# A change to a kernel

A Trainium2 kernel in Tile for eight cores. Each change is traced through the code before it is run; then its result is given, and at the end why.

## The inputs

From the reference program:

~~~python
kernel_name = 'mk_cond_seq_d2_seqx_r4_787b85'
~~~

The reference program's inputs, by name, type and shape, before any split over the cores:

~~~text
x: bfloat16 [2, 1024, 288]
cond_1152: bfloat16 [2, 288]
L0_cond_W_qkv: bfloat16 [288, 864]
L0_cond_b_qkv: bfloat16 [864]
L0_cond_W_proj: bfloat16 [288, 288]
L0_cond_b_proj: bfloat16 [288]
L0_cond_W_fc1: bfloat16 [288, 1152]
L0_cond_b_fc1: bfloat16 [1152]
L0_cond_W_fc2: bfloat16 [1152, 288]
L0_cond_b_fc2: bfloat16 [288]
L0_cond_W_ada: bfloat16 [288, 1728]
L0_cond_b_ada: bfloat16 [1728]
L1_cond_w_adaln: bfloat16 [288, 1728]
L1_cond_b_adaln: bfloat16 [1728]
L1_cond_w_qkv: bfloat16 [288, 864]
L1_cond_b_qkv: bfloat16 [864]
L1_cond_w_proj: bfloat16 [288, 288]
L1_cond_b_proj: bfloat16 [288]
L1_cond_w_gate: bfloat16 [288, 4]
L1_cond_w1: bfloat16 [4, 288, 1152]
L1_cond_b1: bfloat16 [4, 1152]
L1_cond_w2: bfloat16 [4, 1152, 288]
L1_cond_b2: bfloat16 [4, 288]
~~~

## The kernel

This version passes the check below.

~~~python
import concourse.bass as bass
import concourse.tile as tile
from concourse import mybir
from concourse.libnrt import PhysicalAddress, logical_to_physical_core_id
from concourse.masks import make_identity
F32 = mybir.dt.float32
F16 = mybir.dt.float16
BF16 = mybir.dt.bfloat16
ACTF = mybir.ActivationFunctionType
OP = mybir.AluOpType
AX = mybir.AxisListType
PSUM = bass.MemoryType.PSUM
SHIFT = 30.0
DEN_MIN, DEN_MAX = 1e-28, 1e30
QS = 18 ** -0.5
KV_V = 512
KV_W = 512 + 304
GELU = ACTF.Gelu_apprx_tanh
GELU_C = 0.7978845608028654
def input_shard_spec():
    return {"x": ("core_a", ("core_b", "hbm"), None), "cond_1152": ("core_a", None)}
def chip_peers(arm):
    node = arm.node_id_4
    base = arm.logical % 128 - arm.logical % 8
    addr = [PhysicalAddress.from_phys(logical_to_physical_core_id(base + r, node, trn_type="TRN2"))
            for r in range(8)]
    return arm.logical % 8, addr
def kk(k):
    return 97 if k == 2 else 96
def kernel(tc, ins, outs):
    nc = tc.nc
    with tc.tile_pool(name="w", bufs=1) as W, tc.tile_pool(name="act", bufs=1) as A, \
            tc.tile_pool(name="tmp", bufs=3) as T, \
            tc.tile_pool(name="ps_s", bufs=2, space=PSUM) as PS, \
            tc.tile_pool(name="ps_o", bufs=1, space=PSUM) as PO, \
            tc.tile_pool(name="ps_m", bufs=2, space=PSUM) as PM:
        with tc.manual_schedule(engines={mybir.EngineType.PE, mybir.EngineType.Activation, mybir.EngineType.DVE,
                                        mybir.EngineType.Pool}):
            Kernel(tc, nc, ins, outs[0], W, A, T, PS, PO, PM).run()
class Kernel:
    def __init__(self, tc, nc, ins, out, W, A, T, PS, PO, PM):
        self.tc, self.nc, self.ins, self.out = tc, nc, ins, out
        self.W, self.A, self.T, self.PS, self.PO, self.PM = W, A, T, PS, PO, PM
        self.gate_dep = None
        self.last_gelu = None
    def mps(self, dt=F32, n=512):
        return self.PM.tile([128, n], dt, name="ps_m", tag="m")
    def order(self, later, earlier, sync=False):
        self.tc.add_manual_dep(
            later.ins, earlier.ins.name,
            mybir.DependencyInfo(mybir.DependencyClass.Sync if sync else mybir.DependencyClass.NoSync,
                                 mybir.DependencyReason.DATA), reason="order")
    def dma(self, eng, out, in_):
        d = eng.dma_start(out=out, in_=in_)
        if self.gate_dep is not None:
            self.order(d, self.gate_dep, sync=True)
        return d
    def load_aug(self, eng, name, w, b, n, tag=None):
        t = self.W.tile([97, 3, n], BF16, name=name, tag=tag or name)
        self.dma(eng, t[0:96, :, :], w.rearrange("(k p) n -> p k n", p=96))
        self.dma(eng, t[96:97, 2, :], b)
        return t
    def load_qkv(self, l, w, b, engs):
        wr = w.rearrange("(k p) n -> p k n", p=96)
        with self.nc.allow_non_contiguous_dma(reason="16 short runs per bias row"):
            for i in range(2):
                self.dma(engs[1], self.wqk[l][96:97, 2, i, :, :].rearrange("p q (h d) -> p (q h) d", d=32)[:, :, 0:18],
                         b[None, 288 * i:288 * (i + 1)].rearrange("o (h d) -> o h d", d=18))
        self.dma(engs[0], self.qkv_w[l][0:96, :, 0:576], wr[:, :, 0:576])
        self.dma(engs[0], self.qkv_w[l][0:96, :, 576:864], wr[:, :, 576:864])
        self.dma(engs[1], self.qkv_w[l][96:97, 2, 576:864], b[None, 576:864])
    def clear_qk(self, l, eng):
        w = self.wqk[l]
        eng.memset(w[96:97, 2], 0.0)
        for i, v in enumerate((-SHIFT / QS, 1.0)):
            eng.memset(w[96:97, 2, i, :, :].rearrange("p q (h d) -> p (q h) d", d=32)[:, :, 18:19], v)
        eng.memset(w[0:96], 0.0)
    def pad_qk(self, l, engs, parts=(0, 1)):
        w, src = self.wqk[l], self.qkv_w[l]
        for n, (i, q) in enumerate((i, q) for i in parts for q in range(4)):
            engs[n % len(engs)].tensor_copy(
                w[0:96, :, i, q, :].rearrange("p k (h d) -> p k h d", d=32)[:, :, :, 0:18],
                src[0:96, :, i * 288 + q * 72:i * 288 + (q + 1) * 72].rearrange("p k (h d) -> p k h d", d=18))
    def act_set_exp(self):
        p = self.nc.scalar.preload_act_table_set("exp_and_others")
        if self.last_gelu is not None:
            self.order(p, self.last_gelu)
    def ln_stats(self, src):
        nc, T = self.nc, self.T
        st = T.tile([128, 6], F32, name="st", tag="st")
        mv = T.tile([128, 2], F32, name="mv", tag="mv")
        rs = T.tile([128, 1], F32, name="rs", tag="rs")
        nc.vector.bn_stats(st[:], src)
        nc.vector.bn_aggr(mv[:], st[:])
        nc.vector.tensor_scalar(rs[:], mv[:, 1:2], 1e-6, None, OP.add)
        nc.gpsimd.tensor_tensor(rs[:], rs[:], self.mhalf[:], OP.pow)
        return mv, rs
    def ln_stats2(self, x):
        nc, T = self.nc, self.T
        st = T.tile([128, 2, 6], F32, name="st2", tag="st2", bufs=1)
        mv = T.tile([128, 2, 2], F32, name="mv2", tag="mv2", bufs=1)
        rs = T.tile([128, 2], F32, name="rs2", tag="rs2", bufs=1)
        for t in range(2):
            nc.vector.bn_stats(st[:, t, :], x[:, t, :])
        for t in range(2):
            nc.vector.bn_aggr(mv[:, t, :], st[:, t, :])
        nc.vector.tensor_scalar(rs[:], mv[:, :, 1], 1e-6, None, OP.add)
        nc.gpsimd.tensor_tensor(rs[:], rs[:], self.mhalf[:].to_broadcast([128, 2]), OP.pow)
        return [(mv[:, t, :], rs[:, t:t + 1]) for t in range(2)]
    def ln_apply(self, src, xh, mr):
        return self.nc.vector.tensor_scalar(xh, src, mr[0][:, 0:1], mr[1][:], OP.subtract, OP.mult)
    def transposes(self, xh):
        ps = self.PM.tile([96, 3, 128], F16, name="ps_t", tag="m")
        for c in range(3):
            self.nc.tensor.transpose(ps[:, c, :], xh[:, c * 96:(c + 1) * 96], self.ident[:])
        return ps
    def modulate(self, ps, hT, ss, o, act_help):
        nc = self.nc
        for c in range(3):
            if act_help:
                nc.scalar.activation(hT[0:96, c, :], ps[:, c, :], ACTF.Identity,
                                     bias=ss[:, o + c:o + c + 1], scale=ss[:, o + 3 + c:o + 4 + c])
            else:
                nc.vector.tensor_scalar(hT[0:96, c, :], ps[:, c, :],
                                        ss[:, o + 3 + c:o + 4 + c], ss[:, o + c:o + c + 1], OP.mult, OP.add)
    def warm(self, n, pool=None, tag=None):
        ps = pool.tile([128, 512], F32, name="warm", tag=tag) if pool else self.mps()
        for _ in range(n):
            self.nc.tensor.matmul(ps[:], lhsT=self.zero[:, 0:128], rhs=self.zero[:], start=True, stop=True)
    def new_hT(self, name):
        t = self.A.tile([97, 3, 128], F16, name=name)
        self.nc.gpsimd.memset(t[96:97, 2, :], 1.0)
        return t
    def ada_cols(self, l, o, first=False):
        nc = self.nc
        w = self.ada_w[l]
        ss = self.ss[l]
        ps = self.PS.tile([128, 1024], F32, name="s_ps", tag="s") if first else self.mps()
        for jj in range(2):
            j = jj + o // 2
            for c in range(3):
                for k in range(3):
                    nc.tensor.matmul(ps[0:96, jj * 3 + c:jj * 3 + c + 1],
                                     lhsT=w[0:kk(k), k, j * 288 + c * 96:j * 288 + c * 96 + 96],
                                     rhs=self.sc[0:kk(k), k:k + 1], start=(k == 0), stop=(k == 2))
        nc.vector.tensor_copy(ss[:, o:o + 3], ps[0:96, 0:3])
        nc.vector.tensor_scalar(ss[:, o + 3:o + 6], ps[0:96, 3:6], 1.0, None, OP.add)
    def ada_gate(self, l, j, dt=F32):
        nc = self.nc
        ps = self.mps()
        for k in range(3):
            nc.tensor.matmul(ps[:, 0:288], lhsT=self.scb[0:kk(k), k, :],
                             rhs=self.ada_w[l][0:kk(k), k, j * 288:(j + 1) * 288], start=(k == 0), stop=(k == 2))
        gt = self.W.tile([128, 288], dt, name="g%d_%d" % (l, j), tag="g%d%d" % (l, j))
        nc.vector.tensor_copy(gt[:], ps[:, 0:288])
        return gt
    def k_proj(self, l, t, hT, engs, pool=None, tag=None):
        nc = self.nc
        for p, e in enumerate(engs):
            n = 4 // len(engs)
            ps = pool.tile([128, 512], F32, name="k_ps", tag=tag) if pool else self.mps()
            for i in range(n):
                for k in range(3):
                    nc.tensor.matmul(ps[:, i * 128:(i + 1) * 128], lhsT=self.wqk[l][0:kk(k), k, 1, n * p + i, :],
                                     rhs=hT[0:kk(k), k, :], start=(k == 0 and i == 0), stop=(k == 2),
                                     skip_group_check=True)
            dst = self.kv[l][t][0][:, p * n * 128:(p + 1) * n * 128]
            if e is nc.scalar:
                nc.scalar.copy(dst, ps[:, 0:128 * n])
            else:
                nc.vector.tensor_copy(dst, ps[:, 0:128 * n])
    def v_proj(self, l, t, hT):
        nc = self.nc
        ps = self.mps()
        for k in range(3):
            nc.tensor.matmul(ps[:, 0:288], lhsT=hT[0:kk(k), k, :], rhs=self.qkv_w[l][0:kk(k), k, 576:864],
                             start=(k == 0), stop=(k == 2))
        nc.vector.tensor_copy(self.kv[l][t][0][:, KV_V:].rearrange("p (h d) -> p h d", d=19)[:, :, 0:18],
                              ps[:, 0:288].rearrange("p (h d) -> p h d", d=18))
    def q_proj(self, l, t, hT, act, wide=False):
        nc = self.nc
        for p in range(2):
            ps = self.PS.tile([128, 1024], F32, name="q_ps", tag="s") if wide else self.mps()
            for i in range(2):
                for k in range(3):
                    nc.tensor.matmul(ps[:, i * 128:(i + 1) * 128], lhsT=self.wqk[l][0:kk(k), k, 0, 2 * p + i, :],
                                     rhs=hT[0:kk(k), k, :], start=(k == 0 and i == 0), stop=(k == 2),
                                     skip_group_check=True)
            for j in range(4):
                r = slice(32 * j, 32 * j + 32)
                dst, src = self.qm[t][r, j, 2 * p:2 * p + 2, :], ps[r, 0:256].rearrange("p (q n) -> p q n", n=128)
                if p in act:
                    nc.scalar.copy(dst, src)
                else:
                    nc.vector.tensor_copy(dst, src)
    def exchange(self, l, ts):
        tc = self.tc
        recv = [self.kv[l][t][j] for j in range(1, 4) for t in ts]
        with tc.collective(replica_groups=[list(range(8))], shared_outs=[t[:] for t in recv], sems=4) as cc:
            passed = cc.remote_sem_update_broadcast(cc.sems[3]).ins
            for arm in tc.SwitchCoreId([mybir.EngineType.Pool], n=512):
                r, addr = chip_peers(arm)
                for j in range(1, 4):
                    pa = addr[r - r % 4 + (r - j) % 4]
                    for t in ts:
                        cc.remote_dma(self.kv[l][t][j][:], self.kv[l][t][0][:], remote_sem=cc.sems[j - 1],
                                      pid=pa.pnc, routing_id=pa.rid, dma_engine_mask=0xffff)
            for j in range(1, 4):
                cc.wait_inc(cc.sems[j - 1], 16 * len(ts), acquire=[self.kv[l][t][j][:] for t in ts])
            cc.wait_inc(cc.sems[3], passed.remote_sem_inc(), acquire=[self.kv[l][ts[-1]][3][:]])
    def S(self, u):
        nc = self.nc
        l, qt, halves = self.units[u]
        sp = self.PS.tile([128, 2, 512], F32, name="s_ps", tag="s")
        for i, (q, (j, kt)) in enumerate(halves):
            nc.tensor.matmul(sp[:, i, :], lhsT=self.kv[l][kt][j][:, q * 128:(q + 1) * 128],
                             rhs=self.qm[qt][:, :, q, :], start=True, stop=True)
        pt = self.T.tile([128, 2, 512], BF16, name="pt", tag="pt", bufs=3)
        nc.scalar.activation(pt[:], sp[:], ACTF.Exp, scale=QS)
        self.pts[u] = pt
    def PV(self, u):
        nc = self.nc
        l, qt, halves = self.units[u]
        pt = self.pts.pop(u)
        n = self.seen.get((l, qt), 0)
        if n == 0:
            self.o_ps[l, qt] = self.PO.tile([128, 512], F32, name="o_ps%d" % qt, tag="o%d" % qt)
        o = self.o_ps[l, qt]
        last = None
        for i, (q, (j, kt)) in enumerate(halves):
            for jh in range(4):
                h = 4 * q + jh
                last = nc.tensor.matmul(
                    o[:, h * 19:(h + 1) * 19], lhsT=pt[:, i, jh * 128:(jh + 1) * 128],
                    rhs=self.kv[l][kt][j][:, KV_V + h * 19:KV_V + (h + 1) * 19],
                    start=(n == 0 and jh == 0 and i == 0), stop=(n == 15), skip_group_check=True)
        self.seen[l, qt] = n + 1
        return last
    def range_check(self, l, t):
        nc, T = self.nc, self.T
        den = self.o_ps[l, t][:, 0:304].rearrange("p (h d) -> p h d", d=19)[:, :, 18]
        low = T.tile([128, 16], F32, name="low", tag="low", bufs=2)
        good = T.tile([128, 16], F32, name="good", tag="good", bufs=2)
        cnt = T.tile([128, 1], F16, name="cntg", tag="cntg", bufs=2)
        nc.vector.tensor_scalar(low[:], den, DEN_MIN, None, OP.is_ge)
        nc.vector.scalar_tensor_tensor(good[:], den, DEN_MAX, low[:], OP.is_le, OP.mult)
        with nc.allow_low_precision(reason="a count of at most 16 is exact in fp16"):
            nc.vector.tensor_reduce(cnt[:], good[:], AX.X, OP.add)
        return cnt
    def range_flag(self, cnt):
        nc = self.nc
        ps = self.mps()
        nc.tensor.matmul(ps[:, 0:1], lhsT=self.ones[:], rhs=cnt[:], start=True, stop=True)
        flag = self.T.tile([1, 1], mybir.dt.int32, name="flag", tag="flag", bufs=2)
        nc.vector.tensor_scalar(flag[:], ps[0:1, 0:1], 2047.5, None, OP.is_lt)
        return flag
    def true_max_attention(self, l, t):
        tc, nc, T = self.tc, self.nc, self.T
        o = self.o_ps[l, t]
        sp = self.PS.tile([128, 8, 128], F32, name="s_ps", tag="s")
        pT = self.PM.tile([128, 1024], BF16, name="ps_t", tag="m")
        buf = T.tile([128, 36 * 128], BF16, name="hmall", tag="hmall", bufs=2)
        mx = T.tile([128, 2], F32, name="mx", tag="mx", bufs=1)
        pf, pf2 = buf[:, 0:1024], buf[:, 1024:2048]
        qmf = self.qm[t][:].rearrange("p j q n -> p (j q n)")
        pe, dve, act = self.sems[l, t]
        with tc.tile_critical(name="true_max_%d_%d" % (l, t), sync_engine=mybir.EngineType.PE, no_gpsimd_drain=True):
            E = mybir.EngineType
            engs = [E.PE, E.DVE, E.Activation]
            nc.tensor.matmul(o[:, 0:304], lhsT=self.zero[:, 0:128], rhs=self.zero[:, 0:304],
                             start=True, stop=True, skip_group_check=True)
            with nc.Fori(0, 4, engines=engs) as q, nc.Fori(0, 4, engines=engs) as jh:
                n = q * 4 + jh
                nc.tensor.wait_ge(act, n)
                for i in range(8):
                    mm = nc.tensor.matmul(sp[:, i, :], lhsT=qmf[:, bass.ds((jh * 4 + q) * 128, 128)],
                                          rhs=self.kv[l][i % 2][i // 2][:, bass.ds(q * 128, 128)],
                                          start=(i % 4 == 0), stop=True, skip_group_check=True)
                mm.then_inc(pe, 1)
                nc.vector.wait_ge(pe, n * 3 + 1)
                nc.vector.tensor_reduce(mx[:, 0:1], sp[:], AX.XY, OP.max).then_inc(dve, 1)
                nc.vector.wait_ge(dve, n * 3 + 1)
                nc.vector.tensor_scalar(mx[:, 1:2], mx[:, 0:1], -QS, None, OP.mult).then_inc(dve, 1)
                nc.scalar.wait_ge(dve, n * 3 + 2)
                nc.scalar.activation(pf, sp[:].rearrange("p i n -> p (i n)"), ACTF.Exp, bias=mx[:, 1:2],
                                     scale=QS).then_inc(act, 1)
                nc.tensor.wait_ge(act, n + 1)
                for i in range(8):
                    mm = nc.tensor.transpose(pT[:, i * 128:(i + 1) * 128], pf[:, i * 128:(i + 1) * 128],
                                             self.ident_b[:])
                mm.then_inc(pe, 1)
                nc.vector.wait_ge(pe, n * 3 + 2)
                nc.vector.tensor_copy(pf2, pT[:]).then_inc(dve, 1)
                nc.tensor.wait_ge(dve, n * 3 + 3)
                for i in range(8):
                    mm = nc.tensor.matmul(o[:, bass.ds(n * 19, 19)], lhsT=pf2[:, i * 128:(i + 1) * 128],
                                          rhs=self.kv[l][i % 2][i // 2][:, bass.ds(n * 19 + KV_V, 19)],
                                          start=False, stop=(i == 7), skip_group_check=True)
                mm.then_inc(pe, 1)
    def attn_out(self, l, t, xres, xo, wp):
        nc = self.nc
        osb = self.T.tile([128, 288], F16, name="osb", tag="osb", bufs=2)
        rec = self.T.tile([128, 16], F32, name="rec", tag="rec")
        oT = self.oT[l][t]
        def normalize():
            ov = self.o_ps[l, t][:, 0:304].rearrange("p (h d) -> p h d", d=19)
            nc.vector.reciprocal(rec[:], ov[:, :, 18])
            nc.vector.tensor_tensor(osb[:].rearrange("p (h d) -> p h d", d=18), ov[:, :, 0:18],
                                    rec[:, :, None].to_broadcast([128, 16, 18]), OP.mult)
        def o_transpose():
            ps = self.PM.tile([72, 4, 128], F16, name="ps_t", tag="m")
            for c in range(4):
                nc.tensor.transpose(ps[:, c, :], osb[:, c * 72:(c + 1) * 72], self.ident[:])
            nc.vector.tensor_copy(oT[0:72, :, :], ps[:])
        def project():
            ps = self.mps()
            for c in range(4):
                n = 73 if c == 3 else 72
                nc.tensor.matmul(ps[:, 0:288], lhsT=oT[0:n, c, :], rhs=wp()[0:n, c, :], start=(c == 0), stop=(c == 3))
            nc.vector.tensor_tensor(xo[:], ps[:, 0:288], xres, OP.add)
        normalize()
        cnt = self.range_check(l, t)
        yield "norm", 1
        o_transpose()
        flag = self.range_flag(cnt)
        yield "oT", 1
        project()
        E = mybir.EngineType
        bad = nc.values_load(flag[:], engines=[E.PE, E.Activation, E.DVE])
        with self.tc.If(bad > 0):
            self.true_max_attention(l, t)
            normalize()
            o_transpose()
            project()
    def norm_T(self, src, hT, ss, o, gap, label, act_help=False, gap0=0):
        xh = self.T.tile([128, 288], F16, name="xh", tag="xh", bufs=2)
        mr = self.ln_stats(src)
        yield label, gap0
        self.ln_apply(src, xh[:], mr)
        yield label + "A", gap
        self.modulate(self.transposes(xh[:]), hT, ss, o, act_help)
        yield label + "T", 1
    def fc1_group(self, ps, w1, chunks, hT):
        nc = self.nc
        for i, c in enumerate(chunks):
            for k in range(3):
                nc.tensor.matmul(ps[:, i * 128:(i + 1) * 128], lhsT=w1[0:kk(k), k, c * 128:(c + 1) * 128],
                                 rhs=hT[0:kk(k), k, :], start=(k == 0 and i % 4 == 0), stop=(k == 2),
                                 skip_group_check=True)
    def fc2(self, w2, b2, hm, ps):
        nc = self.nc
        nc.tensor.matmul(ps[:, 0:288], lhsT=self.ones[:], rhs=b2[:], start=True, stop=False)
        for c in range(9):
            nc.tensor.matmul(ps[:, 0:288], lhsT=hm[:, c, :], rhs=w2[:, c, :], start=False, stop=(c == 8))
    def chain0(self, t):
        nc, A, T = self.nc, self.A, self.T
        x2 = A.tile([128, 288], F32, name="x2_%d" % t)
        yield from self.attn_out(0, t, self.xt[:, t, :], x2, lambda: self.G["wp0"])
        h2T = self.new_hT("h2T0_%d" % t)
        yield from self.norm_T(x2[:], h2T, self.ss[0], 6, 1, "proj")
        full = T.tile([128, 36, 128], F16, name="hmall", tag="hmall", bufs=2)
        hm = full[:, 0:9, :]
        if t == 0:
            v = full[:, 9:27, :].rearrange("p c n -> p (c n)").bitcast(F32).rearrange("p (c n) -> p c n", n=128)
            th = full[:, 27:36, :]
            for g in range(3):
                r = slice(3 * g, 3 * g + 3)
                ps = self.mps()
                self.fc1_group(ps, self.fc1, range(3 * g, 3 * g + 3), h2T)
                nc.vector.tensor_scalar(hm[:, r, :], ps[:, 0:384].rearrange("p (c n) -> p c n", n=128), 0.5, None,
                                        OP.mult)
                nc.vector.scalar_tensor_tensor(v[:, r, :], hm[:, r, :], 4 * 0.044715, hm[:, r, :], OP.mult, OP.mult)
                nc.vector.scalar_tensor_tensor(v[:, r, :], v[:, r, :], 1.0, hm[:, r, :], OP.add, OP.mult)
                yield "fc1%d" % g, 1
            for g in range(3):
                r = slice(3 * g, 3 * g + 3)
                nc.scalar.activation(th[:, r, :], v[:, r, :], ACTF.Tanh, scale=2 * GELU_C)
                yield "tanh%d" % g, 1
                nc.vector.scalar_tensor_tensor(hm[:, r, :], th[:, r, :], 1.0, hm[:, r, :], OP.add, OP.mult)
        else:
            for g in range(3):
                ps = self.mps()
                self.fc1_group(ps, self.fc1, range(3 * g, 3 * g + 3), h2T)
                self.last_gelu = nc.scalar.activation(hm[:, 3 * g:3 * g + 3, :],
                                                      ps[:, 0:384].rearrange("p (c n) -> p c n", n=128), GELU)
            self.act_set_exp()
        yield "gelu", 1
        ps = self.mps()
        self.fc2(self.w2g, self.b2g, hm, ps)
        x3 = A.tile([128, 288], F32, name="x3_%d" % t)
        nc.vector.tensor_tensor(x3[:], ps[:, 0:288], x2[:], OP.add)
        self.x3[t] = x3
        hT = self.new_hT("hT1_%d" % t)
        yield from self.norm_T(x3[:], hT, self.ss[1], 0, 1, "fc2")
        self.k_proj(1, t, hT, [nc.vector, nc.scalar])
        yield "k", 1
        self.v_proj(1, t, hT)
        self.exchange(1, [t])
        yield "v", 1
        self.q_proj(1, t, hT, (1,) if t else (0, 1))
        yield "q", 1
    def gating(self, hT):
        nc, T = self.nc, self.T
        lg = T.tile([128, 4], F32, name="lg", tag="lg")
        ps = self.mps()
        for k in range(3):
            nc.tensor.matmul(ps[:, 0:4], lhsT=hT[0:96, k, :], rhs=self.L1["gate"][:, k, :],
                             start=(k == 0), stop=(k == 2))
        nc.vector.tensor_copy(lg[:], ps[:, 0:4])
        cnt = T.tile([128, 4], F32, name="cnt", tag="cnt")
        cmp = T.tile([128, 4, 4], F32, name="cmp", tag="cmp")
        for j in range(4):
            lj = lg[:, j:j + 1]
            if j > 0:
                nc.vector.tensor_tensor(cmp[:, j, 0:j], lj.to_broadcast([128, j]), lg[:, 0:j], OP.is_gt)
            nc.vector.tensor_tensor(cmp[:, j, j:4], lj.to_broadcast([128, 4 - j]), lg[:, j:4], OP.is_ge)
        nc.vector.tensor_reduce(cnt[:], cmp[:].rearrange("p j e -> p e j"), AX.X, OP.add)
        sel = T.tile([128, 4], F32, name="sel", tag="sel")
        nc.vector.tensor_scalar(sel[:], cnt[:], 2.5, None, OP.is_lt)
        sl = T.tile([128, 4], F32, name="sl", tag="sl")
        nc.vector.tensor_tensor(sl[:], sel[:], lg[:], OP.mult)
        sm = T.tile([128, 1], F32, name="sm", tag="sm")
        nc.vector.tensor_reduce(sm[:], sl[:], AX.X, OP.add)
        d = T.tile([128, 4], F32, name="d", tag="d")
        nc.vector.tensor_scalar(d[:], lg[:], 2.0, sm[:], OP.mult, OP.subtract)
        nc.scalar.activation(d[:], d[:], ACTF.Tanh, scale=0.5)
        nc.vector.tensor_scalar(d[:], d[:], 0.5, 0.5, OP.mult, OP.add)
        cw = T.tile([128, 4], F32, name="cw", tag="cw")
        nc.vector.tensor_tensor(cw[:], d[:], sel[:], OP.mult)
        return cw
    def chain1(self, t, tail):
        nc, A, T, L1 = self.nc, self.A, self.T, self.L1
        x4 = A.tile([128, 288], F32, name="x4_%d" % t)
        yield from self.attn_out(1, t, self.x3[t][:], x4, lambda: self.G["wp1"])
        h2T = self.new_hT("h2T1_%d" % t)
        yield from self.norm_T(x4[:], h2T, self.ss[1], 6, 1 if tail else 3, "proj",
                               gap0=1 if tail else 0)
        hm = T.tile([128, 36, 128], F16, name="hmall", tag="hmall", bufs=2)
        acc = A.tile([128, 288], F32, name="acc%d" % t)
        def out_expert(e):
            pieces = [(0, 288)] if e < 3 else cuts
            for i, (a, b) in enumerate(pieces):
                ps = self.mps()
                for c in range(9):
                    nc.tensor.matmul(ps[:, 0:b - a], lhsT=hm[:, 9 * e + c, :], rhs=L1["w2"][e][:, c, a:b],
                                     start=(c == 0), stop=(c == 8))
                dst = acc[:] if e < 3 else fin[i][:]
                nc.vector.scalar_tensor_tensor(dst, ps[:, 0:b - a], cw[:, e:e + 1], acc[:, a:b], OP.mult, OP.add)
                if e == 3:
                    gather(i, a, b)
        def gather(i, a, b):
            n = b - a
            fall = A.tile([128, 8, n], BF16, name="fall%d%d" % (t, i))
            with self.tc.collective(replica_groups=[list(range(8))], shared_outs=[fall[:]], sems=1) as cc:
                inc = cc.remote_dma_broadcast_einops(fall[:], fin[i][:], remote_sem=cc.sems[0],
                                                     repeat="R p f -> S p R f")
                cc.wait_inc(cc.sems[0], inc, acquire=[fall[:]])
            of = self.out.rearrange("b (r t p) c -> p (b r) t c", t=2, p=128)
            nc.sync.dma_start(out=of[:, :, t, a:b], in_=fall[:])
        def bias2():
            ps = self.PM.tile([128, 128], F16, name="ps_t", tag="m")
            nc.tensor.transpose(ps[:], cwp[:], self.ident[:])
            cwT = T.tile([128, 128], F16, name="cwT", tag="cwT", bufs=1)
            nc.vector.tensor_copy(cwT[:], ps[:])
            return cwT
        def bias2_add(cwT):
            ps = self.mps()
            nc.tensor.matmul(ps[:, 0:288], lhsT=cwT[:], rhs=self.G["b2g"][:], start=True, stop=True)
            nc.vector.tensor_tensor(acc[:], ps[:, 0:288], x4[:], OP.add)
        def group(ps, c0, c1):
            for i, c in enumerate(range(c0, c1)):
                for k in range(3):
                    nc.tensor.matmul(ps[:, i * 128:(i + 1) * 128],
                                     lhsT=L1["w1"][c // 9][0:kk(k), k, (c % 9) * 128:(c % 9 + 1) * 128],
                                     rhs=h2T[0:kk(k), k, :], start=(k == 0 and i % 4 == 0), stop=(k == 2),
                                     skip_group_check=True)
        def gelu(c0, c1, src):
            self.last_gelu = nc.scalar.activation(hm[:, c0:c1, :], src, GELU)
        cw = self.gating(h2T)
        cwp = self.cwp[t]
        nc.vector.tensor_copy(cwp[:, 0:4], cw[:])
        cuts = [(0, 288)]
        fin = [A.tile([128, b - a], BF16, name="fin%d%d" % (t, i)) for i, (a, b) in enumerate(cuts)]
        yield 1
        c = 0
        while c < 36 and not self.attn_done:
            ps = self.mps()
            group(ps, c, c + 4)
            nc.vector.tensor_copy(hm[:, c:c + 4, :], ps[:].rearrange("p (c n) -> p c n", n=128))
            c += 4
            yield 2
        done = 0
        if c:
            gelu(0, c, hm[:, 0:c, :])
        cwT = None
        while done < 4:
            if c < 36:
                n = min(8, 36 - c)
                ps = self.PS.tile([128, 1024], F32, name="s_ps", tag="s")
                group(ps, c, c + n)
                gelu(c, c + n, ps[:, 0:128 * n].rearrange("p (c n) -> p c n", n=128))
                c += n
                if cwT is None:
                    cwT = bias2()
                yield 1
            if 9 * (done + 1) <= c - 8 or c == 36:
                if done == 0:
                    bias2_add(cwT)
                out_expert(done)
                done += 1
                yield 1
    def b2_rows(self, name):
        t = self.W.tile([128, 288], BF16, name=name)
        self.nc.gpsimd.memset(t[:], 0.0)
        return t
    def run(self):
        tc, nc, ins, W, A, T = self.tc, self.nc, self.ins, self.W, self.A, self.T
        p0, p1 = "L0_cond_", "L1_cond_"
        c_col = W.tile([96, 3], BF16, name="c_col")
        xt = self.xt = A.tile([128, 2, 288], BF16, name="xt")
        ada0 = W.tile([97, 3, 1728], BF16, name="ada0", tag="ada")
        self.ada_w = [ada0]
        self.qkv_w = [W.tile([97, 3, 864], BF16, name="qkv%d" % l) for l in range(2)]
        self.wqk = [W.tile([97, 3, 2, 4, 128], BF16, name="wqk%d" % l) for l in range(2)]
        self.ss = [W.tile([96, 12], F32, name="ss%d" % l) for l in range(2)]
        self.zero = W.tile([128, 512], F16, name="zero")
        self.mhalf = W.tile([128, 1], F32, name="mhalf")
        self.sc = W.tile([97, 3], F16, name="sc")
        self.qm = [A.tile([128, 4, 4, 128], F16, name="qm%d" % t) for t in range(2)]
        self.ident = W.tile([128, 128], F16, name="ident")
        wa = ins[p0 + "W_ada"].rearrange("(k p) n -> p k n", p=96)
        nc.sync.dma_start(out=xt[:], in_=ins["x"][0].rearrange("(t p) c -> p t c", p=128))
        with nc.allow_non_contiguous_dma(reason="tiny"):
            nc.scalar.dma_start(out=c_col[:], in_=ins["cond_1152"][0].rearrange("(k p) -> p k", p=96))
        nc.scalar.dma_start(out=ada0[0:96, :, 0:576], in_=wa[:, :, 0:576])
        nc.sync.dma_start(out=ada0[96:97, 2, :], in_=ins[p0 + "b_ada"][None, :])
        self.act_set_exp()
        nc.vector.memset(self.zero[:], 0.0)
        self.clear_qk(0, nc.vector)
        nc.vector.memset(self.mhalf[:], -0.5)
        nc.vector.memset(self.sc[:], 1.0)
        make_identity(nc, self.ident[:])
        self.ident_b = W.tile([128, 128], BF16, name="ident_b")
        self.load_qkv(0, ins[p0 + "W_qkv"], ins[p0 + "b_qkv"], [nc.scalar, nc.sync])
        self.warm(10)
        nc.gpsimd.memset(self.qm[0][:], 0.0)
        hT = [self.new_hT("hT0_%d" % t) for t in range(2)]
        xh = [T.tile([128, 288], F16, name="xh", tag="xh", bufs=2) for t in range(2)]
        ex = W.tile([96, 3], F32, name="ex")
        nc.scalar.activation(ex[:], c_col[:], ACTF.Exp, scale=-1.0)
        mr = self.ln_stats2(xt)
        nc.vector.tensor_scalar(ex[:], ex[:], 1.0, None, OP.add)
        nc.vector.reciprocal(ex[:], ex[:])
        nc.vector.tensor_tensor(self.sc[0:96, :], ex[:], c_col[:], OP.mult)
        for t in range(2):
            self.gate_dep = self.ln_apply(xt[:, t, :], xh[t][:], mr[t])
        self.dma(nc.sync, ada0[0:96, :, 576:1728], wa[:, :, 576:1728])
        self.pad_qk(0, [nc.gpsimd], (0,))
        self.ada_cols(0, 0, True)
        pt0 = [self.transposes(xh[t][:]) for t in range(2)]
        for t in range(2):
            self.modulate(pt0[t], hT[t], self.ss[0], 0, t == 1)
        self.pad_qk(0, [nc.vector], (1,))
        nc.gpsimd.memset(self.qm[1][:], 0.0)
        self.cwp = [A.tile([128, 128], F16, name="cwp%d" % t) for t in range(2)]
        for t in range(2):
            nc.gpsimd.memset(self.cwp[t][:], 0.0)
        self.scb = W.tile([97, 3, 128], F16, name="scb")
        nc.gpsimd.tensor_copy(self.scb[:], self.sc[:, :, None].to_broadcast([97, 3, 128]))
        self.kv = [[[A.tile([128, KV_W], F16, name="kv%d_%d_%d" % (l, t, j)) for j in range(4)]
                    for t in range(2)] for l in range(2)]
        for l in range(2):
            for t in range(2):
                nc.gpsimd.memset(self.kv[l][t][0][:, KV_V:], 1.0)
        self.oT = [[A.tile([73, 4, 128], F16, name="oT%d_%d" % (l, t)) for t in range(2)] for l in range(2)]
        self.ones = W.tile([128, 128], F16, name="ones")
        def load_proj(eng, l, w, b):
            t = W.tile([73, 4, 288], BF16, name="proj%d" % l, tag="proj")
            nc.gpsimd.memset(t[:], 0.0)
            self.dma(eng, t[0:72], w.rearrange("(k p) n -> p k n", p=72))
            self.dma(eng, t[72:73, 3, :], b)
            return t
        proj = [load_proj(nc.sync, 0, ins[p0 + "W_proj"], ins[p0 + "b_proj"][None, :])]
        fc2 = W.tile([128, 9, 288], BF16, name="fc2")
        self.dma(nc.sync, fc2[:], ins[p0 + "W_fc2"].rearrange("(k p) n -> p k n", p=128))
        b2_0 = self.b2_rows("b2_0")
        self.dma(nc.sync, b2_0[0:1, :], ins[p0 + "b_fc2"][None, :])
        L1 = self.L1 = {}
        G = self.G = {}
        self.x3 = [None, None]
        self.w2g = W.tile([128, 9, 288], F16, name="w2g")
        self.b2g = W.tile([128, 288], F16, name="b2g")
        def fold_gate(l, g):
            wp = W.tile([73, 4, 288], F16, name="wp%d" % l)
            for c in range(4):
                nc.gpsimd.tensor_tensor(wp[:, c, :], proj[l][:, c, :], g[0:73, :], OP.mult)
            return wp
        def hook_load(last):
            self.gate_dep = last
            self.fc1 = self.load_aug(nc.sync, "fc1", ins[p0 + "W_fc1"], ins[p0 + "b_fc1"][None, :], 1152)
            w = W.tile([97, 3, 1728], BF16, name="ada1", tag="ada")
            self.dma(nc.sync, w[0:96], ins[p1 + "w_adaln"].rearrange("(k p) n -> p k n", p=96))
            self.dma(nc.sync, w[96:97, 2, :], ins[p1 + "b_adaln"][None, :])
            self.ada_w.append(w)
            self.clear_qk(1, nc.gpsimd)
            self.load_qkv(1, ins[p1 + "w_qkv"], ins[p1 + "b_qkv"], [nc.sync, nc.sync])
            proj.append(load_proj(nc.sync, 1, ins[p1 + "w_proj"], ins[p1 + "b_proj"][None, :]))
            L1["gate"] = W.tile([96, 3, 4], BF16, name="wgate")
            self.dma(nc.sync, L1["gate"][:], ins[p1 + "w_gate"].rearrange("(k p) n -> p k n", p=96))
            L1["w1"], L1["w2"] = [], []
            self.b2r = self.b2_rows("b2_1")
            self.dma(nc.sync, self.b2r[0:4, :], ins[p1 + "b2"][:, :])
            for e in range(4):
                L1["w1"].append(self.load_aug(nc.sync, "w1_%d" % e, ins[p1 + "w1"][e], ins[p1 + "b1"][e:e + 1], 1152))
                t = W.tile([128, 9, 288], BF16, name="w2_%d" % e)
                self.dma(nc.sync, t[:], ins[p1 + "w2"][e].rearrange("(k p) n -> p k n", p=128))
                L1["w2"].append(t)
        def gate_msa0(last):
            G["wp0"] = fold_gate(0, self.ada_gate(0, 2))
        def gate_mlp0(last):
            g = self.ada_gate(0, 5)
            nc.gpsimd.tensor_tensor(self.b2g[:], b2_0[:], g[:], OP.mult)
            for c in range(9):
                nc.gpsimd.tensor_tensor(self.w2g[:, c, :], fc2[:, c, :], g[:], OP.mult)
        def pad1(last):
            self.pad_qk(1, [nc.gpsimd])
        def gate_msa1(last):
            G["wp1"] = fold_gate(1, self.ada_gate(1, 2))
        def gate_mlp1(last):
            g = self.ada_gate(1, 5, F16)
            G["b2g"] = W.tile([128, 288], F16, name="b2g1")
            nc.vector.tensor_tensor(G["b2g"][:], self.b2r[:], g[:], OP.mult)
            G["g1"] = g
        def fold_w2(e, c0, c1):
            w = L1["w2"][e]
            w16 = w[:].bitcast(F16)
            nc.vector.tensor_tensor(w16[:, c0:c1, :], w[:, c0:c1, :],
                                    G["g1"][:, None, :].to_broadcast([128, c1 - c0, 288]), OP.mult)
            if c1 == 9:
                L1["w2"][e] = w16
        U = self.units = []
        quads = range(4)
        def both(l, qt, k0, k1):
            return [(l, qt, [(q, k0), (q, k1)]) for q in quads]
        def single(l, qt, k):
            return [(l, qt, [(q, k), (q + 1, k)]) for q in (0, 2)]
        U += single(0, 0, (0, 0)) + single(0, 0, (0, 1))
        for j in range(1, 4):
            U += both(0, 0, (j, 0), (j, 1))
        for j in range(4):
            U += both(0, 1, (j, 0), (j, 1))
        for qt in range(2):
            for kt in range(2):
                U += single(1, qt, (0, kt)) + single(1, qt, (1, kt)) + both(1, qt, (2, kt), (3, kt))
        self.sems = {(l, t): [tc.alloc_semaphore("true_max_%s_%d_%d" % (n, l, t)) for n in ("pe", "dve", "act")]
                     for l in range(2) for t in range(2)}
        self.pts, self.seen, self.o_ps = {}, {}, {}
        self.attn_done = False
        N = len(U)
        hooks = {1: lambda last: self.ada_cols(0, 6), 2: gate_msa0, 3: gate_mlp0, 4: hook_load,
                 8: lambda last: self.q_proj(0, 1, hT[1], ()), 21: pad1, 25: lambda last: self.ada_cols(1, 0),
                 34: gate_msa1, 36: gate_mlp1, 46: lambda last: self.ada_cols(1, 6)}
        for e in range(4):
            hooks[38 + 2 * e] = lambda last, e=e: fold_w2(e, 0, 5)
            hooks[39 + 2 * e] = lambda last, e=e: fold_w2(e, 5, 9)
        c00, c01 = self.chain0(0), self.chain0(1)
        c10, c11 = self.chain1(0, False), self.chain1(1, True)
        steps = {
            15: [(c00, "norm")], 16: [(c00, "oT")], 17: [(c00, "proj"), (c00, "projA")], 19: [(c00, "projT")],
            20: [(c00, "fc10")], 21: [(c00, "fc11")], 22: [(c00, "fc12")], 23: [(c00, "tanh0")], 24: [(c00, "tanh1")],
            25: [(c00, "tanh2")], 26: [(c00, "gelu")], 27: [(c00, "fc2")], 28: [(c00, "fc2A")], 29: [(c00, "fc2T")],
            30: [(c00, "k"), (c00, "v")],
            31: [(c01, "norm"), (c00, "q"), (c01, "oT"), (c01, "proj"), (c01, "projA")],
            32: [(c01, "projT")], 33: [(c01, "gelu")], 35: [(c01, "fc2"), (c01, "fc2A")], 37: [(c01, "fc2T")],
            38: [(c01, "k"), (c01, "v")], 39: [(c01, "q")]}
        plan = [[c10, 47, 1]]
        need = {32, 40}
        def gap_of(d):
            return None if d is None else d[1] if isinstance(d, tuple) else d
        def advance(chain, label):
            while next(chain)[0] != label:
                pass
        self.q_proj(0, 0, hT[0], (1,), True)
        self.k_proj(0, 0, hT[0], [nc.vector, nc.scalar])
        self.k_proj(0, 1, hT[1], [nc.vector], self.PO, "o1")
        self.S(0)
        self.S(1)
        self.v_proj(0, 0, hT[0])
        self.v_proj(0, 1, hT[1])
        self.exchange(0, [0, 1])
        for l in range(2):
            for t in range(2):
                nc.gpsimd.memset(self.oT[l][t][:], 1.0)
        nc.gpsimd.memset(self.ones[:], 1.0)
        nc.gpsimd.tensor_copy(self.ident_b[:], self.ident[:])
        ahead = 2
        for u in range(N):
            while ahead < min(N, u + 3) and ahead not in need:
                self.S(ahead)
                ahead += 1
            last = self.PV(u)
            if u in hooks:
                hooks[u](last)
            for chain, label in steps.get(u, ()):
                if chain is None:
                    self.warm(label, self.PO, "o0")
                elif chain == "gelu_set":
                    nc.scalar.preload_act_table_set("gelu_apprx_tanh_and_others")
                else:
                    advance(chain, label)
            for st in plan:
                if st[1] <= u < N - 2:
                    for _ in range(st[2]):
                        st[1] = u
                        d = gap_of(next(st[0], None))
                        if d is None:
                            st[1] = N
                            break
                        if d > 1:
                            st[1] = u + d
                            break
            if u + 1 in need:
                need.remove(u + 1)
                while ahead < min(N, u + 3) and ahead not in need:
                    self.S(ahead)
                    ahead += 1
        self.attn_done = True
        rest = [c11, c10]
        while rest:
            d = gap_of(next(rest[0], None))
            if d is None:
                rest.pop(0)
            elif len(rest) > 1:
                for _ in range(d):
                    if next(rest[1], None) is None:
                        rest.pop(1)
                        break
~~~

## The check

Each version is built for the chip and then run in the instruction-level simulator with its race detector on. The run must end, and the outputs must be finite and agree with the reference within bounds. A version can fail by a data race, a semaphore race, a deadlock, NaN or inf, wrong values, a read of memory that it has not written, or a refusal by the build. The simulator fills memory that was never written with NaN and refuses most reads of bytes that still belong to an earlier tile. Tile gives a tile its slot at its first write; tiles of one tag take their slots in the order in which the code first writes them, while other ready work may be reordered; a deadlock over slots is found when the kernel is built.

## Change 1, to the kernel above

~~~diff
--- before.py
+++ after.py
@@ -658,7 +658,7 @@
         self.attn_done = False
         N = len(U)
         hooks = {1: lambda last: self.ada_cols(0, 6), 2: gate_msa0, 3: gate_mlp0, 4: hook_load,
-                 8: lambda last: self.q_proj(0, 1, hT[1], ()), 21: pad1, 25: lambda last: self.ada_cols(1, 0),
+                 8: lambda last: self.q_proj(0, 1, hT[1], ()), 21: pad1, 13: lambda last: self.ada_cols(1, 0),
                  34: gate_msa1, 36: gate_mlp1, 46: lambda last: self.ada_cols(1, 6)}
         for e in range(4):
             hooks[38 + 2 * e] = lambda last, e=e: fold_w2(e, 0, 5)
@@ -667,14 +667,14 @@
         c10, c11 = self.chain1(0, False), self.chain1(1, True)
         steps = {
             15: [(c00, "norm")], 16: [(c00, "oT")], 17: [(c00, "proj"), (c00, "projA")], 19: [(c00, "projT")],
-            20: [(c00, "fc10")], 21: [(c00, "fc11")], 22: [(c00, "fc12")], 23: [(c00, "tanh0")], 24: [(c00, "tanh1")],
-            25: [(c00, "tanh2")], 26: [(c00, "gelu")], 27: [(c00, "fc2")], 28: [(c00, "fc2A")], 29: [(c00, "fc2T")],
-            30: [(c00, "k"), (c00, "v")],
-            31: [(c01, "norm"), (c00, "q"), (c01, "oT"), (c01, "proj"), (c01, "projA")],
-            32: [(c01, "projT")], 33: [(c01, "gelu")], 35: [(c01, "fc2"), (c01, "fc2A")], 37: [(c01, "fc2T")],
+            20: [(c00, "fc10")], 21: [(c00, "fc11")], 22: [(c00, "fc12"), (c00, "tanh0")], 23: [(c00, "tanh1")],
+            24: [(c00, "tanh2")], 25: [(c00, "gelu"), (c00, "fc2"), (c00, "fc2A")], 28: [(c00, "fc2T")],
+            29: [(c00, "k")], 30: [(c00, "v")],
+            31: [(c01, "norm"), (c00, "q"), (c01, "oT"), (None, 1), (c01, "proj"), (c01, "projA")],
+            33: [(c01, "projT"), (c01, "gelu")], 34: [(c01, "fc2"), (c01, "fc2A")], 37: [(c01, "fc2T")],
             38: [(c01, "k"), (c01, "v")], 39: [(c01, "q")]}
         plan = [[c10, 47, 1]]
-        need = {32, 40}
+        need = {32}
         def gap_of(d):
             return None if d is None else d[1] if isinstance(d, tuple) else d
         def advance(chain, label):
~~~

### Trace

1. The diff, hunk by hunk.
   - Hooks: `ada_cols(1, 0)` moves from u=25 to u=13. It touches `ada_w[1]`, `sc`, `ss[1][:, 0:6]` and a PM slot of tag "m".
   - Steps for c00: `tanh0` moves to 22, `tanh1` to 23, `tanh2` to 24. `gelu`, `fc2` and `fc2A` come at 25, `fc2T` at 28, `k` at 29, `v` at 30.
   - Steps for c01 at 31: a `(None, 1)` entry goes between `oT` and `proj`, which touches the PO tag "o0". `projT` and `gelu` move to 33, `fc2` and `fc2A` to 34. The entries for 37, 38 and 39 stay.
   - `need = {32, 40}` becomes `need = {32}`. This touches the point at which `S(40)` is emitted, and so `kv[1][1][0]`, `qm[0]`, the PS tag "s" and the tag "pt".

2. The hook at 13. Is `self.ada_w[1]` defined by then? `hook_load` runs at u=4 and does `self.ada_w.append(w)`, so index 1 exists at 13. Its tile has tag "ada" with bufs=1, so its first DMA needs the release of `ada0`. The last readers of `ada0` are `ada_cols(0, 0)` in the prologue, `ada_cols(0, 6)` at u=1, `ada_gate(0, 2)` at u=2 and `ada_gate(0, 5)` at u=3. All of them come before the load in the code, so no cycle forms. The matmuls at 13 wait for the DMA, and that DMA waits on PV(4) and the ada0 readers. The cost is PE waiting, not a deadlock.

3. Who reads `ss[1][:, 0:6]`? The `modulate` for c00 reads it at `fc2T`, now u=28, and the one for c01 at 37. Both follow 13. Columns 6:12 are still written at 46, before `chain1` starts at 47. No column is read early.

4. The label order for c00. `advance` loops until the label matches, so a list out of order would run past it. The chain yields norm, oT, proj, projA, projT, fc10, fc11, fc12, tanh0, tanh1, tanh2, gelu, fc2, fc2A, fc2T, k, v, q. The new list visits 15 norm, 16 oT, 17 proj and projA, 19 projT, 20 fc10, 21 fc11, 22 fc12 and tanh0, 23 tanh1, 24 tanh2, 25 gelu, fc2, fc2A, 28 fc2T, 29 k, 30 v, 31 q. That is the same order with nothing skipped. For c01: norm, oT, proj, projA at 31, projT and gelu at 33, fc2 and fc2A at 34, fc2T at 37, k and v at 38, q at 39. That also agrees.

5. Do the operands of the earlier c00 steps exist? `w2g` and `b2g` are made at u=3. `wqk[1]` is padded by `pad1` at 21, and `k_proj(1, 0)` runs at 29. The V columns come from `load_qkv(1, ...)` at u=4, before 30. All writers precede their readers in the code.

6. The `(None, 1)` entry. The loop takes `if chain is None: self.warm(label, self.PO, "o0")`, so n=1. `warm` allocates a [128, 512] F32 tile, one 2 KiB bank, in a pool with bufs=1. The previous "o0" tile is `o_ps[0, 0]`. Its last users are `normalize`, `range_check` and the `If` block of chain0(0), all emitted by the advance to "proj" at 17. The next "o0" tile is `o_ps[1, 0]`, allocated at PV(32). The warm matmul at 31 lies between them, with start and stop set and `zero` as operands. The slot order is consistent and no wait closes a cycle.

7. The unit indices behind `need`. U gets 2+2 units from the two `single(0, 0, ...)` calls (0–3), then 3×4 (4–15), then 4×4 (16–31). For l=1, qt=0, kt=0: 2+2+4 units, 32–39. For kt=1: 40–47. So unit 40 is the first of `single(1, qt, (0, kt))` with kt=1: `(1, 0, [(0, (0, 1)), (1, (0, 1))])`.

8. What does S(40) read? In `S`, the stationary operand is `self.kv[l][kt][j][:, q * 128:(q + 1) * 128]`, that is `kv[1][1][0]` columns 0:128 and 128:256. The moving operand is `qm[0][:, :, q, :]`, which c00 "q" rewrites at 31. That is in time.

9. Who writes `kv[1][1][0]` columns 0:512? The prologue does `nc.gpsimd.memset(self.kv[l][t][0][:, KV_V:], 1.0)`, which covers 512:816 only. The K columns come from `k_proj(1, 1, ...)`, whose `dst` is `self.kv[l][t][0][:, p * n * 128:(p + 1) * n * 128]`. It runs in c01 on the advance to "k", listed at step 38. The received blocks are j=1..3, so no exchange writes j=0.

10. When is S(40) emitted? At u=31, after the steps, 32 leaves `need` and S(32), S(33) go out. At u=32 the top loop emits S(34), and so on: at u=37 it emits S(39), leaving ahead=40. At u=38 the top condition is `ahead < min(N, u + 3) and ahead not in need`: 40 < 41, and 40 is no longer in the set. S(40) is emitted there, ahead of PV(38) and of `steps.get(38)`, which holds `(c01, "k")`. Under the old set it waited until the end of u=39, after k, v and q of c01.

11. Could the scheduler still put the K write first? The read precedes the write in the code, so dependency tracking makes `k_proj` wait for the read as a write after read. Nothing makes the read wait for it. PE, Activation, DVE and Pool are also under `manual_schedule`. The tile is a separately named one in a bufs=1 pool, so the slot belongs to it since the memset, and columns 0:256 are simply never filled by then. S(40) therefore loads unwritten SBUF as weights.

12. Remaining reads of that kind. S(41) at the top of u=39 also reads j=0, columns 256:512, but `k_proj` at 38 precedes it. S(42) onwards reads j=1 after `exchange(1, [1])`, emitted at 38. So S(40) alone is early. The "pt" tag holds units 38, 39 and 40, three tiles for bufs=3, so no slot deadlock comes first.

13. Weighing. The early S(40) is certain on every schedule, since no writer of those columns precedes it. It meets unwritten bytes that the simulator has filled with NaN. The exponential, PV(40) and the row sums would then carry NaN, but the read of unwritten memory is the first event. Everything else in the diff orders cleanly. The forecast is failure by a read of never-written memory, with NaN as the neighbouring way of reporting it.

Verdict before the run: it reads memory that it has not written, or goes out of bounds (chance of passing: 3 in 100).

### Result

The version read memory that it had not written, or went out of bounds.

~~~text
concourse.bass_interp.WorkerFailure: Worker process crashed during simulation: 1 (exit code 1), 2 (exit code 1), 3 (exit code 1), 4 (exit code 1), 5 (exit code 1), 6 (exit code 1), 7 (exit code 1), 8 (exit code 1)
Worker 1 raised RuntimeError: Attempt to read data for sbuf tensor kv1_1_0_248 (id: 45) accessed memory that's uninitialized
(The other workers' errors are in this exception's `raised`, and on stderr.)
~~~

## Trying a fix

Step 10 found this fault, with steps 8 and 9: `kv1_1_0_248` in worker 1's message is `kv[1][1][0]`, read by `S(40)` before `k_proj(1, 1, ...)`. The line `need = {32}` set it off; restoring 40 keeps the new step schedule.

~~~diff
--- before.py
+++ after.py
@@ -675,5 +675,5 @@
             38: [(c01, "k"), (c01, "v")], 39: [(c01, "q")]}
         plan = [[c10, 47, 1]]
-        need = {32}
+        need = {32, 40}
         def gap_of(d):
             return None if d is None else d[1] if isinstance(d, tuple) else d
~~~

With 40 in `need`, `S(40)` follows the steps of u=39, so k, v and q of c01 precede it in the code. At most three `pt` tiles are still live. The moved c00 and c01 steps keep their label order, and the `warm` tile fits between the two users of "o0". The remaining risk is a fault in the moved hook or steps hidden by the first crash; none shows in the order of the writers. Chance of passing: 93 in 100.

The patched version passed the check.

The run confirms that restoring 40 closes the read, with every moved step kept; the patched version was not run on a chip. The patch cures the fault by restoring the old hold. It gives up the look-ahead of `S(40)` over the steps of u=38 and u=39, and that of `S(41)` over the steps of u=39. Moving `(c01, "k")` to the end of step 37 would also put the K writer before `S(40)`, but no run tested that.

## Why change 1 failed

The rule comes from the code and the message: a read traced before its writer gets no dependency on it. The kernel before the change kept 40 in `need`, so `S(40)` came at the end of u=39, after the K projection of c01 at 38.

By the code a chip would be harmed too: TensorE would take leftover SBUF bytes as K, and the scores of unit 40 would be wrong (not run).

The trace in hindsight. Step 10 decided it, with step 9 naming the writers; its trip count recounts correctly. Step 12 is false in "S(42) onwards reads j=1": of units 42 to 47, 42 and 43 read j=1 and 44 to 47 read j=2 and j=3, and units 48 and 49 read j=0 of kt=0. Its conclusion that `S(40)` alone is early still holds. Step 1 is false in that c01's `gelu` moves to 33: it was listed at 33 before the change, and only `projT` moves there, from 32. Nothing later rests on that. Step 11 answers from the code that scheduling could not put the K write first. The patched version passed with the hook at 13, the moved steps and the `warm` entry in place, so the check found no second fault. No step rested on left-out lines.

To carry over. When a change thins a list that holds back look-ahead work, find for each removed entry the trip that now emits it, and check that the writer of its operands is emitted earlier, including within the same trip.
